# A change to a kernel

A Trainium2 kernel in raw Bass. Each change is traced through the code before it is run; then its result is given, and at the end why.

## The inputs

From the reference program:

~~~python
kernel_name = 'mk_seq_postln_d1_jaxref_r8_af33ec'
_drawn_inputs = setup_inputs
def setup_inputs(seed: int=0):
    np.random.seed(seed)
    _w = jnp.asarray
    def _L0_attn_setup():
        import jax, jax.numpy as jnp
        import numpy as np
        B, S, D = (4, 512, 128)
        key = jax.random.key(seed)
        ks = jax.random.split(key, 7)
        scale = 1.0 / np.sqrt(D)
        return {'x': jax.random.normal(ks[0], (B, S, D), dtype=jnp.float32), 'W_in': jax.random.normal(ks[1], (D, D), dtype=jnp.float32) * scale, 'W_select': jax.random.normal(ks[2], (D, D), dtype=jnp.float32) * scale, 'W_gate': jax.random.normal(ks[3], (D, D), dtype=jnp.float32) * scale, 'W_out': jax.random.normal(ks[4], (D, D), dtype=jnp.float32) * scale, 'W_delta': jax.random.normal(ks[5], (D, D), dtype=jnp.float32) * scale, 'log_a': jax.random.normal(ks[6], (D,), dtype=jnp.float32) * 0.1}
    _L0_attn_in = _L0_attn_setup()
    def _L0_ffn_setup():
        import jax, jax.numpy as jnp
        import numpy as np
        TOPK = 8
        BN_EPS = 1e-05
        key = jax.random.key(seed)
        ks = jax.random.split(key, 5)
        b, n, d = (2, 128, 128)
        h, nk, kd = (8, 32, 128)
        ne = nk * nk
        scale = 0.02
        return {'inputs': jax.random.normal(ks[0], (b, n, d), jnp.float32), 'gamma': jnp.ones((d,), jnp.float32), 'beta': jnp.zeros((d,), jnp.float32), 'w_q': jax.random.normal(ks[1], (2 * h * kd, d), jnp.float32) * scale, 'keys': jax.random.normal(ks[2], (h, nk, 2, kd), jnp.float32) * scale, 'key_in': jax.random.normal(ks[3], (ne, d), jnp.float32) * scale, 'key_out': jax.random.normal(ks[4], (ne, d), jnp.float32) * scale}
    _L0_ffn_in = _L0_ffn_setup()
    _d = {'L0_attn_x': _L0_attn_in['x'], 'L0_attn_W_in': _L0_attn_in['W_in'], 'L0_attn_W_select': _L0_attn_in['W_select'], 'L0_attn_W_gate': _L0_attn_in['W_gate'], 'L0_attn_W_out': _L0_attn_in['W_out'], 'L0_attn_W_delta': _L0_attn_in['W_delta'], 'L0_attn_log_a': _L0_attn_in['log_a'], 'L0_ffn_gamma': _L0_ffn_in['gamma'], 'L0_ffn_beta': _L0_ffn_in['beta'], 'L0_ffn_w_q': _L0_ffn_in['w_q'], 'L0_ffn_keys': _L0_ffn_in['keys'], 'L0_ffn_key_in': _L0_ffn_in['key_in'], 'L0_ffn_key_out': _L0_ffn_in['key_out']}
    _x0 = _d['L0_attn_x']
    _d['L0_attn_x'] = jax.random.normal(jax.random.fold_in(jax.random.key(seed), 1), (4, 1024, 128), dtype=_x0.dtype)
    del _x0
    return _d
def setup_inputs(seed=0):
    import zlib
    import numpy as np
    out = dict(_drawn_inputs(seed))
    spreads = {'L0_ffn_gamma': (1.0, 0.6), 'L0_ffn_beta': (0.0, 0.8)}
    factors = {'L0_attn_log_a': 7.388,
     'L0_ffn_w_q': 8.0,
     'L0_ffn_keys': 8.0,
     'L0_ffn_key_in': 8.0,
     'L0_ffn_key_out': 8.0}
    for name, (base, spread) in spreads.items():
        noise = np.random.default_rng([zlib.crc32(name.encode()), seed]).standard_normal(out[name].shape)
        drawn = base * np.exp(spread * noise) if base else spread * noise
        out[name] = jnp.asarray(drawn.astype(out[name].dtype))
    for name, factor in factors.items():
        out[name] = (out[name] * factor).astype(out[name].dtype)
    return out
~~~

## The kernel

This version passes the check below. Parts that the changes do not touch are left out, as marked.

~~~python
from contextlib import ExitStack
import concourse.bass as bass
from concourse import mybir
ALU = mybir.AluOpType
ACT = mybir.ActivationFunctionType
AX_X = mybir.AxisListType.X
F32 = mybir.dt.float32
F16 = mybir.dt.float16
U16 = mybir.dt.uint16
U32 = mybir.dt.uint32
I32 = mybir.dt.int32
P = 128
LN_EPS = 1e-5
BN_EPS = 1e-5
W_SCALE = 2.0 ** 14
RANK = 4096.0
CODE_BASE = 128
EXP_CAP = 40.0
LAG = 3
def seqffn_kernel(nc, x, w_in, w_select, w_gate, w_out, w_delta, log_a, gamma, beta, w_q, keys,
                  key_in, key_out, out):
    B, S, D = x.shape
    H, NK, _, KD = keys.shape
    NE = NK * NK
    TOPK = 8
    T = B * S // P
    CH = 4
    CW = CH * P
    NCH = T // CH
    RING = 4
    ROW_CH = S // CW
    ROWS = 2 * H
    RH = 2 * H
    NCAND = 20
    SL = H * TOPK
    NS = T // 2
    SW = 2 * P
    NI, NJ = 64, 16
    JR = NJ // 2
    assert D == P and KD == P and NK == 32 and H == 8 and NE == NI * NJ
    x_v = x.rearrange("b (n p e) d -> p (b n) e d", p=P, e=2)
    out_v = out.rearrange("b (n p e) d -> p (b n) e d", p=P, e=2)
    with ExitStack() as ctx:
        def sb(name, shape, dt=F32):
            return ctx.enter_context(nc.sbuf_tensor(name, shape, dt))
        def sem(name):
            return ctx.enter_context(nc.semaphore(name))
        psum = ctx.enter_context(nc.psum_tensor("psum", [P, 8 * 512], F32))
        def bank(i):
            return psum[:, i * 512:(i + 1) * 512]
        ident = sb("ident", [P, P])
# ... lines 52 to 60 left out
        ko = sb("ko", [P, NJ, P])
        msim = sb("msim", [P, ROWS * NK])
        wq = sb("wq", [P, ROWS, P])
        arena = sb("arena", [P, 24576])
        WIDE = NCH * CW
        xT, zd, ln1 = (arena[:, i * WIDE:(i + 1) * WIDE].rearrange("p (c w) -> p c w", c=NCH) for i in range(3))
        tin, sel, gate, states, outg = (
            arena[:, 3 * WIDE + i * RING * CW:3 * WIDE + (i + 1) * RING * CW].rearrange("p (k w) -> p k w", k=RING)
            for i in range(5))
        st1 = sb("st1", [P, T, 6])
        mv1 = sb("mv1", [P, T, 2])
        rstd1 = sb("rstd1", [P, T])
        nmr1 = sb("nmr1", [P, T])
        x1 = sb("x1", [P, T, P])
        x1T = sb("x1T", [P, T * P])
        bst = sb("bst", [P, NCH, 6])
# ... lines 77 to 101 left out
        XW, YW = P * NI // 2, P * NJ // 2
# ... lines 103 to 106 left out
        AW = NJ * P
# ... lines 108 to 110 left out
        gl = arena[:, at_gl:at_gl + 4 * AW].rearrange("p (u j w) -> p u j w", u=4, j=NJ)
        zf = nat[:, 0:CH, :]
        st2 = sb("st2", [P, CH, 6])
        mv2 = sb("mv2", [P, CH, 2])
        rstd2 = sb("rstd2", [P, CH])
        nmr2 = sb("nmr2", [P, CH])
        outb = nat[:, CH:2 * CH, :]
        words16 = words[:, :, :, :].rearrange("p w h c -> p w (h c)").bitcast(U16).rearrange(
            "p w (c s) -> p w c s", s=2)
        picked16 = picked[:, :, :, :].rearrange("p w h k -> p w (h k)").bitcast(U16).rearrange(
            "p w (k s) -> p w k s", s=2)
        ex16 = ex[:, :].bitcast(U16).rearrange("p (c s) -> p s c", s=2)
        exk16 = exk[:, :, :].rearrange("p h k -> p (h k)").bitcast(U16).rearrange(
            "p (k s) -> p s k", s=2)
        b_xT, b_delta = (bank(0), bank(1)), (bank(2), bank(3))
        b_in, b_sel, b_gate = (bank(4), bank(7)), (bank(5), bank(2)), (bank(6), bank(3))
        b_decay, b_y1 = bank(0), bank(1)
        b_w, b_m = (bank(7), bank(6), bank(4), bank(4), bank(5)), bank(1)
        b_x1T = tuple(bank(i) for i in (0, 1, 2, 3))
        b_sim, b_p, b_g = (bank(0), bank(1)), 2, (bank(4), bank(5))
        b_lists = bank(7)[:, 0:256].bitcast(F16)
        y2 = psum[:, 6 * 512:8 * 512].rearrange("p (e w) -> p e w", e=2)[:, :, 256:512].rearrange(
            "p e (m d) -> p e m d", m=2)
        y_last = psum[:, 4 * 512:6 * 512].rearrange("p (e w) -> p e w", e=2)[:, :, 0:P]
        names = """iota_done ld_w ld_wout ld_keys ld_experts ld_rest ld_x0 ld_x1 ld_x2 ld_x3 ld_x4 ld_x5 ld_x6 ld_x7 c_ident c_iota
            c_misc w_trn w_evac m_mm m_evac c_cols c_nega
            xT_mm xT_evac z_delta z_out zc_done e_done ln_done sp_done z_in z_sel z_gate decay_done
            sel_one tin_done sel_done gate_done upd_done scan_done gated y1_mm x1_sum st1_done mv1_done sd1
            rstd1_done nmr1_done             nrm nrm_act x1T_mm x1T_evac bst_done bmv_done bsd_done bsd_inv bsc_half bsc_mu bsc_done
            xn_done sim_mm sims_ready vals_done idx_done ixf_done cand_done top_done dif_done ex_done
            lo_done code_done dt_done sgn_done hi_done picked_done exk_done codes_done z_done zinv_done
            wk_done whi_done wlo_done conv_done lists_mm lists_evac hoty_done hot_done
            p_mm p_evac g_mm gelu_done a_done a_tail y2_mm zf_done st2_done mv2_done sd2 rstd2_done nmr2_done
            out_done stored""".split()
        s = {n: sem(n) for n in names}
        W_GROUPS = ((0, 4), (4, 5), (5, 9), (9, 13), (13, 17))
        block = ctx.enter_context(nc.Block())
        def wait(eng, name, value):
            if value <= 0:
                return
            eng.wait_ge(s[name], value)
        def by_parity(cols):
            return cols.rearrange("d (m p e) -> d m e p", p=P, e=2)
        @block.sync
        def _(sp_eng):
            for c in range(NCH):
                sp_eng.dma_start(x1[:, c * CH:(c + 1) * CH, :].rearrange("p (m e) d -> p m e d", e=2),
                                 x_v[:, 2 * c:2 * c + 2]).then_inc(s[f"ld_x{c}"], 16)
                if c == 0:
# ... lines 160 to 180 left out
        def _(pool):
            pool.memset(ident[:, :], 0.0)
            pool.memset(ident16[:, :], 0.0)
            pool.memset(eps[:, :], LN_EPS).then_inc(s["c_misc"], 1)
            pool.wait_ge(s["c_misc"], 1)
            for m in (ident, ident16):
                pool.affine_select(out=m[:, :], in_=m[:, :], compare_op=ALU.not_equal, fill=1.0, base=0,
                                   pattern=[[-1, P]], channel_multiplier=1).then_inc(s["c_ident"], 1)
            pool.iota(iota_i[:, 0:NI], pattern=[[NJ, NI], [0, 2]], base=0, channel_multiplier=0)
            pool.iota(iota_i[:, NI:], pattern=[[1, NJ], [0, 2]], base=0, channel_multiplier=0).then_inc(s["c_iota"], 1)
            def update(c):
                k = c % RING
                wait(pool, "sel_done", c + 1)
                pool.tensor_scalar(sel[:, k], sel[:, k], 1.0, None, ALU.add).then_inc(s["sel_one"], 1)
                wait(pool, "sel_one", c + 1)
                wait(pool, "tin_done", c + 1)
                pool.tensor_tensor(tin[:, k], sel[:, k], tin[:, k], ALU.mult).then_inc(s["upd_done"], 1)
            for c in range(NCH):
                update(c)
            def candidate_sums(m):
                wait(pool, "vals_done", m * 2 + 2)
                wait(pool, "top_done", m)
                wait(pool, "dt_done", m)
                vx, vy = vals[:, 0], vals[:, 1]
                pool.tensor_tensor(cand[:, :, 0:8], vx[:, :, 0:1].to_broadcast([P, RH, 8]), vy, ALU.add)
                pool.tensor_tensor(cand[:, :, 8:12], vx[:, :, 1:2].to_broadcast([P, RH, 4]), vy[:, :, 0:4], ALU.add)
                pool.tensor_tensor(cand[:, :, 12:16].rearrange("p h (a b) -> p h a b", a=2),
                                   vx[:, :, 2:4].unsqueeze(3).to_broadcast([P, RH, 2, 2]),
                                   vy[:, :, 0:2].unsqueeze(2).to_broadcast([P, RH, 2, 2]), ALU.add)
                pool.tensor_tensor(cand[:, :, 16:20], vx[:, :, 4:8], vy[:, :, 0:1].to_broadcast([P, RH, 4]),
                                   ALU.add).then_inc(s["cand_done"], 1)
                wait(pool, "cand_done", m + 1)
                wait(pool, "ex_done", m)
                pool.tensor_tensor(dif[:, :, :], cand[:, :, :], cand[:, :, 0:1].to_broadcast([P, RH, NCAND]),
                                   ALU.subtract).then_inc(s["dif_done"], 1)
            def candidate_codes(m):
                wait(pool, "idx_done", m * 2 + 2)
                pool.tensor_copy(iyf[:, :, :], idx[:, 1])
                pool.tensor_scalar(ixf[:, :, :], idx[:, 0], float(CODE_BASE), float(NK), ALU.add, ALU.mult).then_inc(
                    s["ixf_done"], 1)
                wait(pool, "ixf_done", m + 1)
                wait(pool, "hi_done", m)
                iy = iyf[:, :, :]
                pool.tensor_tensor(code[:, :, 0:8], ixf[:, :, 0:1].to_broadcast([P, RH, 8]), iy, ALU.add)
                pool.tensor_tensor(code[:, :, 8:12], ixf[:, :, 1:2].to_broadcast([P, RH, 4]), iy[:, :, 0:4], ALU.add)
                pool.tensor_tensor(code[:, :, 12:16].rearrange("p h (a b) -> p h a b", a=2),
                                   ixf[:, :, 2:4].unsqueeze(3).to_broadcast([P, RH, 2, 2]),
                                   iy[:, :, 0:2].unsqueeze(2).to_broadcast([P, RH, 2, 2]), ALU.add)
                pool.tensor_tensor(code[:, :, 16:20], ixf[:, :, 4:8], iy[:, :, 0:1].to_broadcast([P, RH, 4]),
                                   ALU.add).then_inc(s["code_done"], 1)
            def over_eighth(m):
                wait(pool, "top_done", m + 1)
                wait(pool, "sgn_done", m)
                pool.tensor_tensor(above[:, :, :], cand[:, :, :], top[:, :, 7:8].to_broadcast([P, RH, NCAND]),
                                   ALU.subtract).then_inc(s["dt_done"], 1)
            def halves(m):
                wait(pool, "lists_mm", m)
                wait(pool, "wk_done", m + 1)
                flat = wk[:, :, :].rearrange("p h k -> p (h k)")
                pool.tensor_copy(lists[:, 2, :], flat).then_inc(s["whi_done"], 1)
                wait(pool, "whi_done", m + 1)
                pool.tensor_tensor(lists[:, 3, :], flat, lists[:, 2, :], ALU.subtract).then_inc(s["wlo_done"], 1)
            def weigh(m):
                wait(pool, "p_evac", m * 2 + 2)
                wait(pool, "gelu_done", (m // 2 + 1) * JR)
                for r in range(4):
                    js = slice(4 * r, 4 * r + 4)
                    pool.tensor_tensor(gl[:, m % 4, js], pn[:, m % 3, js], gl[:, m % 4, js],
                                       ALU.mult).then_inc(s["a_done"], 1)
            for m in range(NS + 1):
                if m < NS:
# ... lines 252 to 262 left out
        def _(act):
# ... lines 264 to 266 left out
            act.dma_start(nat[:, 4, :], w_out).then_inc(s["ld_wout"], 16)
            def weights_out(g):
                lo, hi = W_GROUPS[g]
                act.wait_ge(s["w_trn"], g + 1)
                act.activation(trn[:, lo:hi, :], b_w[g][:, 0:(hi - lo) * P], ACT.Copy,
                               scale=0.25 if g == 1 else 1.0).then_inc(s["w_evac"], 1)
            act.wait_ge(s["ld_rest"], 48)
            act.activation(a_base[:, :], cols[:, 0:1], ACT.Sigmoid).then_inc(s["c_cols"], 1)
            act.wait_ge(s["c_cols"], 1)
            act.mul(neg_a[:, :], a_base[:, :], -1.0).then_inc(s["c_nega"], 1)
            weights_out(0)
            weights_out(1)
            for c in range(NCH + 1):
                if c < NCH:
                    wait(act, "z_delta", c + 1)
                    act.activation(zd[:, c], b_delta[c % 2], ACT.Copy).then_inc(s["z_out"], 1)
                if c >= 1:
                    wait(act, "zc_done", c)
                    act.activation(ln1[:, c - 1], ln1[:, c - 1], ACT.Exp).then_inc(s["e_done"], 1)
            weights_out(2)
            for c in range(NCH):
                wait(act, "e_done", c + 1)
                act.activation(ln1[:, c], ln1[:, c], ACT.Ln, bias=1.0).then_inc(s["ln_done"], 1)
            act.wait_ge(s["m_mm"], 1)
            act.activation(msim[:, :], b_m, ACT.Copy).then_inc(s["m_evac"], 1)
            act.wait_ge(s["c_nega"], 1)
            for c in range(NCH):
                k = c % RING
                wait(act, "z_sel", c + 1)
                wait(act, "upd_done", c + 1 - RING)
                act.activation(sel[:, k], b_sel[c % 2], ACT.Tanh, scale=0.5).then_inc(s["sel_done"], 1)
                wait(act, "z_in", c + 1)
                wait(act, "scan_done", c + 1 - RING)
                act.activation(tin[:, k], b_in[c % 2], ACT.Tanh).then_inc(s["tin_done"], 1)
                wait(act, "z_gate", c + 1)
                wait(act, "gated", c + 1 - RING)
                act.activation(gate[:, k], b_gate[c % 2], ACT.Tanh, scale=0.5).then_inc(s["gate_done"], 1)
                wait(act, "sp_done", c + 1)
                wait(act, "scan_done", c)
                act.activation(b_decay, zd[:, c], ACT.Exp, scale=neg_a[:, 0:1]).then_inc(s["decay_done"], 1)
            for g in range(3, 5):
                weights_out(g)
            act.wait_ge(s["mv1_done"], 6)
            act.wait_ge(s["c_misc"], 1)
            act.activation(rstd1[:, :], mv1[:, :, 1], ACT.Sqrt, bias=eps[:, 0:1]).then_inc(s["sd1"], 1)
            def norm_here(c):
                act.wait_ge(s["nmr1_done"], 1)
                for n in range(c * CH, (c + 1) * CH):
                    end = act.activation(x1[:, n, :], x1[:, n, :], ACT.Identity, bias=nmr1[:, n:n + 1],
                                         scale=rstd1[:, n:n + 1])
                end.then_inc(s["nrm_act"], 1)
            for c in range(NCH):
                if c % 2 == 0 and c < 6:
                    norm_here(c + 1)
                wait(act, "x1T_mm", c + 1)
                act.activation(x1T[:, c * CW:(c + 1) * CW], b_x1T[c % RING], ACT.Copy).then_inc(s["x1T_evac"], 1)
            act.wait_ge(s["bmv_done"], 1)
            act.activation(bsd[:, :], bmv[:, 1:2], ACT.Sqrt, bias=eps[:, 0:1]).then_inc(s["bsd_done"], 1)
            act.wait_ge(s["bsc_done"], 1)
            act.wait_ge(s["x1T_evac"], NCH)
            def normed(m):
                wait(act, "sim_mm", m * 2)
                act.activation(xn[:, :, :].rearrange("d t (g e) -> d t g e", e=2),
                               x1T[:, m * SW:(m + 1) * SW].rearrange("d (e t g) -> d t g e", e=2, t=2),
                               ACT.Identity, bias=bsc[:, 1:2], scale=bsc[:, 0:1]).then_inc(s["xn_done"], 1)
            def sims_out(m):
                for t in range(2):
                    wait(act, "sim_mm", m * 2 + (t + 1))
                    wait(act, "idx_done", m * 2 - 3 + t)
                    act.activation(sims[:, m % 2, t].rearrange("p r k -> p (r k)"), b_sim[t], ACT.Copy).then_inc(
                        s["sims_ready"], 1)
            def exps(m):
                wait(act, "dif_done", m + 1)
                wait(act, "lo_done", m)
                act.activation(ex[:, :], dif[:, :, :].rearrange("p h c -> p (h c)"), ACT.Exp).then_inc(s["ex_done"], 1)
            def low_halves(m):
                wait(act, "ex_done", m + 1)
                wait(act, "picked_done", m)
                act.activation(words16[:, :, :, 0], ex16, ACT.Copy).then_inc(s["lo_done"], 1)
            def signs(m):
                wait(act, "dt_done", m + 1)
                wait(act, "hi_done", m)
                act.activation(sgn[:, :], above[:, :, :].rearrange("p h c -> p (h c)"), ACT.Sign).then_inc(s["sgn_done"], 1)
            def convert(m):
                wait(act, "codes_done", m + 1)
                wait(act, "lists_mm", m)
                act.activation(lists[:, 0:2, :], codes[:, :, :], ACT.Copy).then_inc(s["conv_done"], 1)
            def lists_out(m):
                wait(act, "lists_mm", m + 1)
                wait(act, "hot_done", m * 2)
                act.activation(listsT[:, :, :].rearrange("p f t -> p (f t)"), b_lists, ACT.Copy).then_inc(s["lists_evac"], 1)
            def p_out(m, hf):
                wait(act, "p_mm", m * 2 + hf + 1)
                if hf == 0:
                    wait(act, "a_done", (m - 2) * 4)
                src = psum[:, b_p * 512:(b_p + 2) * 512].rearrange("p (t g j) -> p j t g", t=2, j=NJ)
                dst = pn[:, m % 3].rearrange("p j (t g) -> p j t g", t=2)[:, :, :, 32 * hf:32 * hf + 32]
                act.activation(dst, src, ACT.Copy, scale=1.0 / W_SCALE).then_inc(s["p_evac"], 1)
            def gelus(q):
                wait(act, "y2_mm", q * 2 - 2)
                for r in range(JR):
                    wait(act, "g_mm", q * JR + (r + 1))
                    act.activation(gl[:, (2 * q) % 4:(2 * q) % 4 + 2, 2 * r:2 * r + 2, :].rearrange("p m j w -> p j m w"),
                                   b_g[r % 2].rearrange("p (j m w) -> p j m w", j=2, m=2), ACT.Gelu).then_inc(
                                       s["gelu_done"], 1)
            def spread2(q):
                wait(act, "mv2_done", q + 1)
                wait(act, "nmr2_done", q)
                wait(act, "out_done", q)
                act.activation(rstd2[:, :], mv2[:, :, 1], ACT.Sqrt, bias=eps[:, 0:1]).then_inc(s["sd2"], 1)
            def norm_out(q):
                wait(act, "nmr2_done", q + 1)
                wait(act, "stored", q * 16)
                for t in range(CH):
                    end = act.activation(outb[:, t, :], zf[:, t, :], ACT.Identity, bias=nmr2[:, t:t + 1],
                                         scale=rstd2[:, t:t + 1])
                end.then_inc(s["out_done"], 1)
            def spread2_half(u):
                n = slice(2 * u, 2 * u + 2)
                act.wait_ge(s["mv2_done"], NCH + u)
                act.wait_ge(s["out_done"], NCH - 1)
                act.activation(rstd2[:, n], mv2[:, n, 1], ACT.Sqrt, bias=eps[:, 0:1]).then_inc(s["sd2"], 1)
            def norm_out_half(u):
                act.wait_ge(s["nmr2_done"], NCH + u)
                act.wait_ge(s["stored"], 16 * (NCH - 1))
                for t in range(2 * u, 2 * u + 2):
                    end = act.activation(outb[:, t, :], zf[:, t, :], ACT.Identity, bias=nmr2[:, t:t + 1],
                                         scale=rstd2[:, t:t + 1])
                end.then_inc(s["out_done"], 1)
# ... lines 396 to 398 left out
            for m in range(NS + 1):
# ... lines 400 to 413 left out
                if m + 2 < NS:
                    normed(m + 2)
                if m % 2 and m < NS:
                    gelus(m // 2)
                if m >= 5 and m % 2:
                    spread2(m // 2 - 2)
                if m < NS:
                    signs(m)
                if m >= 6 and m % 2 == 0:
                    norm_out(m // 2 - 3)
                if m >= 1:
# ... lines 425 to 432 left out
        def _(dve):
            dve.wait_ge(s["c_iota"], 1)
            dve.tensor_copy(iota[:, :, :], iota_i[:, :, :]).then_inc(s["iota_done"], 1)
            def evac_x(c):
                wait(dve, "xT_mm", c + 1)
                dve.tensor_copy(by_parity(xT[:, c]), b_xT[c % 2].rearrange("d (m e p) -> d m e p", m=2, e=2)).then_inc(
                    s["xT_evac"], 1)
            def capped(c):
                wait(dve, "z_out", c + 1)
                dve.tensor_scalar(ln1[:, c], zd[:, c], EXP_CAP, None, ALU.min).then_inc(s["zc_done"], 1)
            def softplus(c):
                wait(dve, "ln_done", c + 1)
                dve.scalar_tensor_tensor(out=zd[:, c], in0=ln1[:, c], scalar=1e-4, in1=zd[:, c], op0=ALU.max,
                                         op1=ALU.max).then_inc(s["sp_done"], 1)
            def scan(c):
                k = c % RING
                wait(dve, "upd_done", c + 1)
                wait(dve, "decay_done", c + 1)
                wait(dve, "scan_done", c)
                dve.tensor_tensor_scan(states[:, k], b_decay, tin[:, k],
                                       0.0 if c % ROW_CH == 0 else states[:, k - 1, CW - 1:CW],
                                       ALU.mult, ALU.add).then_inc(s["scan_done"], 1)
            def gate_out(c):
                k = c % RING
                wait(dve, "gate_done", c + 1)
                wait(dve, "scan_done", c + 1)
                wait(dve, "y1_mm", c + 1 - RING)
                dve.scalar_tensor_tensor(out=outg[:, k], in0=gate[:, k], scalar=1.0, in1=states[:, k], op0=ALU.add,
                                         op1=ALU.mult).then_inc(s["gated"], 1)
            def add_y(c):
                wait(dve, "y1_mm", c + 1)
                mine = x1[:, c * CH:(c + 1) * CH, :]
                dve.tensor_tensor(mine, b_y1.rearrange("p (t d) -> p t d", t=CH), mine, ALU.add).then_inc(s["x1_sum"], 1)
                wait(dve, "x1_sum", c + 1)
                for t in range(CH):
                    dve.bn_stats(st1[:, c * CH + t, :], x1[:, c * CH + t, :]).then_inc(s["st1_done"], 1)
            for c in range(NCH + 1):
                if c < NCH:
                    evac_x(c)
                if c >= 1:
                    capped(c - 1)
            for c in range(NCH):
                softplus(c)
            for c in range(NCH + LAG):
                if c < NCH:
                    scan(c)
                    gate_out(c)
                if c >= LAG:
                    add_y(c - LAG)
            dve.wait_ge(s["st1_done"], T)
            dve.tensor_tensor(mv1[:, :, 0], st1[:, :, 1], st1[:, :, 4], ALU.add).then_inc(s["mv1_done"], 1)
            dve.tensor_tensor(mv1[:, :, 1], st1[:, :, 1], st1[:, :, 4], ALU.subtract).then_inc(s["mv1_done"], 1)
            dve.tensor_tensor(rstd1[:, :], st1[:, :, 2], st1[:, :, 5], ALU.add).then_inc(s["mv1_done"], 1)
            dve.wait_ge(s["mv1_done"], 3)
            dve.tensor_scalar(mv1[:, :, 0], mv1[:, :, 0], 0.5, None, ALU.mult).then_inc(s["mv1_done"], 1)
            dve.scalar_tensor_tensor(out=mv1[:, :, 1], in0=mv1[:, :, 1], scalar=0.25, in1=mv1[:, :, 1],
                                     op0=ALU.mult, op1=ALU.mult).then_inc(s["mv1_done"], 1)
            dve.wait_ge(s["mv1_done"], 5)
            dve.scalar_tensor_tensor(out=mv1[:, :, 1], in0=rstd1[:, :], scalar=1.0 / D, in1=mv1[:, :, 1],
                                     op0=ALU.mult, op1=ALU.add).then_inc(s["mv1_done"], 1)
            dve.wait_ge(s["sd1"], 1)
            dve.reciprocal(rstd1[:, :], rstd1[:, :]).then_inc(s["rstd1_done"], 1)
            dve.wait_ge(s["rstd1_done"], 1)
            dve.scalar_tensor_tensor(out=nmr1[:, :], in0=mv1[:, :, 0], scalar=-1.0, in1=rstd1[:, :],
                                     op0=ALU.mult, op1=ALU.mult).then_inc(s["nmr1_done"], 1)
            def norm_x1(c):
                for n in range(c * CH, (c + 1) * CH):
                    end = dve.tensor_scalar(x1[:, n, :], x1[:, n, :], mv1[:, n:n + 1, 0], rstd1[:, n:n + 1],
                                            ALU.subtract, ALU.mult)
                end.then_inc(s["nrm"], 1)
            def batch_stats(c):
                wait(dve, "x1T_evac", c + 1)
                dve.bn_stats(bst[:, c, :], b_x1T[c % RING]).then_inc(s["bst_done"], 1)
            for c in (0, 2):
                norm_x1(c)
            batch_stats(0)
            batch_stats(1)
            norm_x1(4)
            batch_stats(2)
            norm_x1(6)
            batch_stats(3)
            norm_x1(7)
            for c in range(4, NCH):
                batch_stats(c)
            dve.wait_ge(s["bst_done"], NCH)
            dve.bn_aggr(bmv[:, :], bst[:, :, :]).then_inc(s["bmv_done"], 1)
            dve.wait_ge(s["bsd_done"], 1)
            dve.reciprocal(bsd[:, :], bsd[:, :]).then_inc(s["bsd_inv"], 1)
            dve.wait_ge(s["bsd_inv"], 1)
            dve.tensor_tensor(bsc[:, 0:1], bsd[:, :], cols[:, 1:2], ALU.mult).then_inc(s["bsc_half"], 1)
            dve.wait_ge(s["bsc_half"], 1)
            dve.tensor_tensor(bsd[:, :], bsc[:, 0:1], bmv[:, 0:1], ALU.mult).then_inc(s["bsc_mu"], 1)
            dve.wait_ge(s["bsc_mu"], 1)
            dve.tensor_tensor(bsc[:, 1:2], cols[:, 2:3], bsd[:, :], ALU.subtract).then_inc(s["bsc_done"], 1)
            def greatest(m):
                for t in range(2):
                    wait(dve, "sims_ready", m * 2 + (t + 1))
                    wait(dve, "idx_done", m * 2 - 1 + t)
                    for r in range(ROWS):
                        p, h = r // H, r % H
                        end = dve.max(vals[:, p, t * H + h, :], sims[:, m % 2, t, r, :])
                    end.then_inc(s["vals_done"], 1)
            def indices(m):
                for t in range(2):
                    wait(dve, "vals_done", m * 2 + (t + 1))
                    for r in range(ROWS):
                        p, h = r // H, r % H
                        end = dve.max_index(idx[:, p, t * H + h, :], vals[:, p, t * H + h, :], sims[:, m % 2, t, r, :])
                    end.then_inc(s["idx_done"], 1)
            def top_sums(m):
                wait(dve, "cand_done", m + 1)
                for r in range(RH):
                    end = dve.max(top[:, r, :], cand[:, r, :])
                end.then_inc(s["top_done"], 1)
            def pack(m):
                wait(dve, "code_done", m + 1)
                wait(dve, "sgn_done", m + 1)
                wait(dve, "picked_done", m)
                dve.scalar_tensor_tensor(
                    out=words16[:, :, :, 1],
                    in0=sgn[:, :].unsqueeze(1).to_broadcast([P, 2, RH * NCAND]), scalar=RANK,
                    in1=code[:, :, :].rearrange("p h c -> p (h c)").unsqueeze(1).to_broadcast([P, 2, RH * NCAND]),
                    op0=ALU.mult, op1=ALU.add).then_inc(s["hi_done"], 1)
            def pick(m):
                wait(dve, "lo_done", m + 1)
                wait(dve, "hi_done", m + 1)
                for w in range(2):
                    for r in range(RH):
                        end = dve.max(picked[:, w, r, :], words[:, w, r, :])
                end.then_inc(s["picked_done"], 1)
            def weights_and_codes(m):
                wait(dve, "conv_done", m)
                wait(dve, "picked_done", m + 1)
                dve.tensor_copy(exk16, picked16[:, :, :, 0]).then_inc(s["exk_done"], 1)
                dve.tensor_scalar(codes[:, 0, :], picked16[:, 0, :, 1], NE - NJ, None, ALU.bitwise_and)
                wait(dve, "exk_done", m + 1)
                dve.reduce_sum(zsum[:, :], exk[:, :, :], AX_X).then_inc(s["z_done"], 1)
# ... lines 570 to 575 left out
                dve.scalar_tensor_tensor(out=wk[:, :, :], in0=exk[:, :, :], scalar=W_SCALE,
                                         in1=zinv[:, :].unsqueeze(2).to_broadcast([P, RH, TOPK]), op0=ALU.mult,
                                         op1=ALU.mult).then_inc(s["wk_done"], 1)
            def hots_of(m, hf):
                at = slice(32 * hf, 32 * hf + 32)
                def spread(f, n):
                    v = listsT[:, f, 64 * hf:64 * hf + 64].rearrange("p (g s) -> p g s", s=2)
                    return v.unsqueeze(2).to_broadcast([P, 32, n, 2])
# ... lines 584 to 590 left out
                dve.tensor_tensor(hotw[:, 0, at], hoty[:, at], spread(2, NJ), ALU.mult)
                dve.tensor_tensor(hotw[:, 1, at], hoty[:, at], spread(3, NJ), ALU.mult).then_inc(s["hot_done"], 1)
            def residual(q):
                wait(dve, "out_done", q)
                wait(dve, "y2_mm", q * 2 + 2)
                dve.tensor_tensor(zf.rearrange("p (m e) d -> p m e d", e=2), y2.rearrange("p e m d -> p m e d"),
                                  x1[:, q * CH:(q + 1) * CH, :].rearrange("p (m e) d -> p m e d", e=2),
                                  ALU.add).then_inc(s["zf_done"], 1)
                wait(dve, "zf_done", q + 1)
                for t in range(CH):
# ... lines 601 to 606 left out
            def scales(q):
                wait(dve, "sd2", q + 1)
                dve.reciprocal(rstd2[:, :], rstd2[:, :]).then_inc(s["rstd2_done"], 1)
                wait(dve, "rstd2_done", q + 1)
                dve.scalar_tensor_tensor(out=nmr2[:, :], in0=mv2[:, :, 0], scalar=-1.0, in1=rstd2[:, :],
                                         op0=ALU.mult, op1=ALU.mult).then_inc(s["nmr2_done"], 1)
            for m in range(NS + 1):
                if m < NS:
# ... lines 615 to 629 left out
            def last_residual(u):
                n = slice(2 * u, 2 * u + 2)
                dve.wait_ge(s["out_done"], NCH - 1)
                dve.wait_ge(s["y2_mm"], NS - 1 + u)
                dve.tensor_tensor(zf[:, n, :], y2[:, :, 0] if u == 0 else y_last, x1[:, T - 4 + 2 * u:T - 2 + 2 * u, :],
                                  ALU.add).then_inc(s["zf_done"], 1)
                dve.wait_ge(s["zf_done"], NCH + u)
                for t in range(2 * u, 2 * u + 2):
# ... lines 638 to 643 left out
            def last_scales(u):
                n = slice(2 * u, 2 * u + 2)
                dve.wait_ge(s["sd2"], NCH + u)
                dve.reciprocal(rstd2[:, n], rstd2[:, n]).then_inc(s["rstd2_done"], 1)
                dve.wait_ge(s["rstd2_done"], NCH + u)
                dve.scalar_tensor_tensor(out=nmr2[:, n], in0=mv2[:, n, 0], scalar=-1.0, in1=rstd2[:, n],
                                         op0=ALU.mult, op1=ALU.mult).then_inc(s["nmr2_done"], 1)
            residual(NCH - 2)
            dve.wait_ge(s["gelu_done"], NCH * JR)
            for hf in range(2):
# ... lines 654 to 658 left out
                dve.tensor_tensor(a, pn[:, (NS - 1) % 3].rearrange("p j (t g) -> p j t g", t=2)[:, :, :, at], a,
                                  ALU.mult).then_inc(s["a_tail"], 1)
            for u in range(2):
                last_residual(u)
                last_scales(u)
        @block.tensor
        def _(pe):
            def weights(g):
                lo, hi = W_GROUPS[g]
                for n in range(lo, hi):
                    end = pe.transpose(b_w[g][:, (n - lo) * P:(n - lo + 1) * P], nat[:, n, :], ident[:, :])
                end.then_inc(s["w_trn"], 1)
            def turn_x(c):
                wait(pe, f"ld_x{c}", 16)
                wait(pe, "xT_evac", c - 1)
                for t in range(CH):
                    end = pe.transpose(b_xT[c % 2][:, t * P:(t + 1) * P], x1[:, c * CH + t, :], ident[:, :])
                end.then_inc(s["xT_mm"], 1)
            def project_delta(c):
                wait(pe, "xT_evac", c + 1)
                wait(pe, "z_out", c - 1)
                pe.matmul(b_delta[c % 2], trn[:, 0, :], xT[:, c], start=True, stop=True).then_inc(s["z_delta"], 1)
            def project(c):
                for n, to, done, used in ((2, b_sel, "z_sel", "sel_done"), (1, b_in, "z_in", "tin_done"),
                                          (3, b_gate, "z_gate", "gate_done")):
                    wait(pe, used, c - 1)
                    pe.matmul(to[c % 2], trn[:, n, :], xT[:, c], start=True, stop=True).then_inc(s[done], 1)
            def project_out(c):
                wait(pe, "gated", c + 1)
                wait(pe, "x1_sum", c)
                for t in range(CH):
                    end = pe.matmul(b_y1[:, t * P:(t + 1) * P], by_parity(outg[:, c % RING])[:, t // 2, t % 2],
                                    trn[:, 4, :], start=True, stop=True)
                end.then_inc(s["y1_mm"], 1)
            pe.wait_ge(s["c_ident"], 2)
            turn_x(0)
            pe.wait_ge(s["ld_w"], 64)
            weights(0)
            pe.wait_ge(s["ld_wout"], 16)
            weights(1)
            pe.wait_ge(s["w_evac"], 1)
            for c in range(NCH):
                if c + 1 < NCH:
                    turn_x(c + 1)
                project_delta(c)
            pe.wait_ge(s["ld_keys"], 16 * 3)
            weights(2)
            pe.wait_ge(s["w_evac"], 3)
            for r in range(ROWS):
                p, h = r // H, r % H
                end = pe.matmul(b_m[:, r * NK:(r + 1) * NK], wq[:, r, :],
                                trn[:, 5 + 2 * (h // 4) + p, (h % 4) * NK:(h % 4 + 1) * NK], start=True, stop=True)
            end.then_inc(s["m_mm"], 1)
            pe.wait_ge(s["z_out"], NCH)
            for c in range(NCH):
                project(c)
                if c == LAG:
                    pe.wait_ge(s["m_evac"], 1)
                if c >= LAG:
                    project_out(c - LAG)
            for c in range(NCH - LAG, NCH):
                project_out(c)
            pe.wait_ge(s["ld_experts"], 16 * 4)
            pe.wait_ge(s["tin_done"], NCH)
            pe.wait_ge(s["sel_done"], NCH)
            for g in range(3, 5):
                weights(g)
            for c in range(NCH):
                if c in (1, 3, 5):
                    wait(pe, "nrm_act", c // 2 + 1)
                else:
                    wait(pe, "nrm", (1, 0, 2, 0, 3, 0, 4, 5)[c])
                wait(pe, "bst_done", c + 1 - RING)
                for t in range(CH):
                    end = pe.transpose(b_x1T[c % RING][:, t * P:(t + 1) * P], x1[:, c * CH + t, :], ident[:, :])
                end.then_inc(s["x1T_mm"], 1)
            pe.wait_ge(s["x1T_evac"], NCH)
            def scores(m):
                wait(pe, "xn_done", m + 1)
                for t in range(2):
                    wait(pe, "sims_ready", m * 2 - 1 + t)
                    pe.matmul(b_sim[t], xn[:, t], msim[:, :], start=True, stop=True).then_inc(s["sim_mm"], 1)
            def lists_turned(m):
                wait(pe, "conv_done", m + 1)
                wait(pe, "wlo_done", m + 1)
                wait(pe, "lists_evac", m)
                for f in range(4):
                    end = pe.transpose(b_lists[:, f * P:(f + 1) * P], lists[:, f, :], ident16[:, :])
                end.then_inc(s["lists_mm"], 1)
# ... lines 748 to 760 left out
            def experts_in(q):
                tokens = x1T[:, q * CW:(q + 1) * CW].rearrange("d (m e p) -> d e m p", m=2, e=2)
                for r in range(JR):
                    wait(pe, "gelu_done", q * JR + r - 1)
                    for b in range(2):
                        for e in range(2):
                            end = pe.matmul(b_g[r % 2][64 * e:64 * e + 64, b * SW:(b + 1) * SW],
                                            trn[:, 9 + r, 64 * b:64 * b + 64], tokens[:, e], start=True, stop=True)
                    end.then_inc(s["g_mm"], 1)
            def experts_out(m):
                wait(pe, "zf_done", m // 2)
                for j in range(NJ):
                    if m < NS - 1:
                        wait(pe, "a_done", m * 4 + j // 4 + 1)
                    else:
                        pe.wait_ge(s["a_tail"], 2)
                    for e in range(2):
                        rows = slice(64 * e, 64 * e + 64)
                        end = pe.matmul(y2[:, e, m % 2] if m < NS - 1 else y_last[:, e], gl[rows, m % 4, j, :], ko[rows, j, :], start=(j == 0),
                                        stop=(j == NJ - 1))
                end.then_inc(s["y2_mm"], 1)
# ... lines 782 to 804 left out
_INS = ['L0_attn_x', 'L0_attn_W_in', 'L0_attn_W_select', 'L0_attn_W_gate', 'L0_attn_W_out', 'L0_attn_W_delta',
        'L0_attn_log_a', 'L0_ffn_gamma', 'L0_ffn_beta', 'L0_ffn_w_q', 'L0_ffn_keys', 'L0_ffn_key_in',
        'L0_ffn_key_out']
def kernel(**inputs):
# ... lines 809 to 814 left out
    for name in _INS:
        a = _np.ascontiguousarray(inputs[name])
        arrays[f"in_{name}_dram"] = a
        args.append(nc.dram_tensor(f"in_{name}_dram", a.shape, _mybir.dt.from_np(a.dtype), kind="ExternalInput").ap())
    shape = inputs['L0_attn_x'].shape
    args.append(nc.dram_tensor("out_0_dram", shape, _mybir.dt.float32, kind="ExternalOutput").ap())
# ... lines 821 to 824 left out
~~~

## The check

Each version is built for the chip and then run in the instruction-level simulator with its race detector on. The run must end, and the outputs must be finite and agree with the reference within bounds. A version can fail by a data race, a semaphore race, a deadlock, NaN or inf, wrong values, a read of memory that it has not written, or a refusal by the build. The simulator fills memory that was never written with NaN and refuses most reads of bytes that still belong to an earlier tile.

## Change 1, to the kernel above

~~~diff
--- before.py
+++ after.py
@@ -16,7 +16,7 @@
 RANK = 4096.0
 CODE_BASE = 128
 EXP_CAP = 40.0
-LAG = 3
+LAG = 2
 def seqffn_kernel(nc, x, w_in, w_select, w_gate, w_out, w_delta, log_a, gamma, beta, w_q, keys,
                   key_in, key_out, out):
     B, S, D = x.shape
@@ -123,9 +123,9 @@
         exk16 = exk[:, :, :].rearrange("p h k -> p (h k)").bitcast(U16).rearrange(
             "p (k s) -> p s k", s=2)
         b_xT, b_delta = (bank(0), bank(1)), (bank(2), bank(3))
-        b_in, b_sel, b_gate = (bank(4), bank(7)), (bank(5), bank(2)), (bank(6), bank(3))
-        b_decay, b_y1 = bank(0), bank(1)
-        b_w, b_m = (bank(7), bank(6), bank(4), bank(4), bank(5)), bank(1)
+        b_in, b_sel, b_gate = (bank(4), bank(7)), (bank(5), bank(2)), (bank(6), bank(6))
+        b_decay, b_y1 = bank(0), (bank(1), bank(3))
+        b_w, b_m = (bank(7), bank(6), bank(3), bank(4), bank(5)), bank(1)
         b_x1T = tuple(bank(i) for i in (0, 1, 2, 3))
         b_sim, b_p, b_g = (bank(0), bank(1)), 2, (bank(4), bank(5))
         b_lists = bank(7)[:, 0:256].bitcast(F16)
@@ -135,8 +135,8 @@
         names = """iota_done ld_w ld_wout ld_keys ld_experts ld_rest ld_x0 ld_x1 ld_x2 ld_x3 ld_x4 ld_x5 ld_x6 ld_x7 c_ident c_iota
             c_misc w_trn w_evac m_mm m_evac c_cols c_nega
             xT_mm xT_evac z_delta z_out zc_done e_done ln_done sp_done z_in z_sel z_gate decay_done
-            sel_one tin_done sel_done gate_done upd_done scan_done gated y1_mm x1_sum st1_done mv1_done sd1
-            rstd1_done nmr1_done             nrm nrm_act x1T_mm x1T_evac bst_done bmv_done bsd_done bsd_inv bsc_half bsc_mu bsc_done
+            sel_tanh tin_done sel_done gate_done upd_done scan_done gated y1_mm x1_sum st1_done mv1_done sd1
+            rstd1_done nmr1_done             nrm nrm_act nrm_pool x1T_mm x1T_evac bst_done bmv_done bsd_done bsd_inv bsc_half bsc_mu bsc_done
             xn_done sim_mm sims_ready vals_done idx_done ixf_done cand_done top_done dif_done ex_done
             lo_done code_done dt_done sgn_done hi_done picked_done exk_done codes_done z_done zinv_done
             wk_done whi_done wlo_done conv_done lists_mm lists_evac hoty_done hot_done
@@ -191,12 +191,16 @@
             def update(c):
                 k = c % RING
                 wait(pool, "sel_done", c + 1)
-                pool.tensor_scalar(sel[:, k], sel[:, k], 1.0, None, ALU.add).then_inc(s["sel_one"], 1)
-                wait(pool, "sel_one", c + 1)
                 wait(pool, "tin_done", c + 1)
                 pool.tensor_tensor(tin[:, k], sel[:, k], tin[:, k], ALU.mult).then_inc(s["upd_done"], 1)
             for c in range(NCH):
                 update(c)
+            pool.wait_ge(s["rstd1_done"], 1)
+            for c in (6, 7):
+                for n in range(c * CH, (c + 1) * CH):
+                    end = pool.tensor_scalar(x1[:, n, :], x1[:, n, :], mv1[:, n:n + 1, 0], rstd1[:, n:n + 1],
+                                             ALU.subtract, ALU.mult)
+                end.then_inc(s["nrm_pool"], 1)
             def candidate_sums(m):
                 wait(pool, "vals_done", m * 2 + 2)
                 wait(pool, "top_done", m)
@@ -287,23 +291,26 @@
             for c in range(NCH):
                 wait(act, "e_done", c + 1)
                 act.activation(ln1[:, c], ln1[:, c], ACT.Ln, bias=1.0).then_inc(s["ln_done"], 1)
-            act.wait_ge(s["m_mm"], 1)
-            act.activation(msim[:, :], b_m, ACT.Copy).then_inc(s["m_evac"], 1)
             act.wait_ge(s["c_nega"], 1)
             for c in range(NCH):
                 k = c % RING
                 wait(act, "z_sel", c + 1)
                 wait(act, "upd_done", c + 1 - RING)
-                act.activation(sel[:, k], b_sel[c % 2], ACT.Tanh, scale=0.5).then_inc(s["sel_done"], 1)
+                act.activation(sel[:, k], b_sel[c % 2], ACT.Tanh, scale=0.5).then_inc(s["sel_tanh"], 1)
                 wait(act, "z_in", c + 1)
                 wait(act, "scan_done", c + 1 - RING)
                 act.activation(tin[:, k], b_in[c % 2], ACT.Tanh).then_inc(s["tin_done"], 1)
+                wait(act, "sel_tanh", c + 1)
+                act.activation(sel[:, k], sel[:, k], ACT.Identity, bias=1.0).then_inc(s["sel_done"], 1)
                 wait(act, "z_gate", c + 1)
                 wait(act, "gated", c + 1 - RING)
                 act.activation(gate[:, k], b_gate[c % 2], ACT.Tanh, scale=0.5).then_inc(s["gate_done"], 1)
                 wait(act, "sp_done", c + 1)
                 wait(act, "scan_done", c)
                 act.activation(b_decay, zd[:, c], ACT.Exp, scale=neg_a[:, 0:1]).then_inc(s["decay_done"], 1)
+                if c == 0:
+                    act.wait_ge(s["m_mm"], 1)
+                    act.activation(msim[:, :], b_m, ACT.Copy).then_inc(s["m_evac"], 1)
             for g in range(3, 5):
                 weights_out(g)
             act.wait_ge(s["mv1_done"], 6)
@@ -316,7 +323,7 @@
                                          scale=rstd1[:, n:n + 1])
                 end.then_inc(s["nrm_act"], 1)
             for c in range(NCH):
-                if c % 2 == 0 and c < 6:
+                if c in (0, 2):
                     norm_here(c + 1)
                 wait(act, "x1T_mm", c + 1)
                 act.activation(x1T[:, c * CW:(c + 1) * CW], b_x1T[c % RING], ACT.Copy).then_inc(s["x1T_evac"], 1)
@@ -462,7 +469,7 @@
             def add_y(c):
                 wait(dve, "y1_mm", c + 1)
                 mine = x1[:, c * CH:(c + 1) * CH, :]
-                dve.tensor_tensor(mine, b_y1.rearrange("p (t d) -> p t d", t=CH), mine, ALU.add).then_inc(s["x1_sum"], 1)
+                dve.tensor_tensor(mine, b_y1[c % 2].rearrange("p (t d) -> p t d", t=CH), mine, ALU.add).then_inc(s["x1_sum"], 1)
                 wait(dve, "x1_sum", c + 1)
                 for t in range(CH):
                     dve.bn_stats(st1[:, c * CH + t, :], x1[:, c * CH + t, :]).then_inc(s["st1_done"], 1)
@@ -509,10 +516,8 @@
             batch_stats(1)
             norm_x1(4)
             batch_stats(2)
-            norm_x1(6)
-            batch_stats(3)
-            norm_x1(7)
-            for c in range(4, NCH):
+            norm_x1(5)
+            for c in range(3, NCH):
                 batch_stats(c)
             dve.wait_ge(s["bst_done"], NCH)
             dve.bn_aggr(bmv[:, :], bst[:, :, :]).then_inc(s["bmv_done"], 1)
@@ -678,16 +683,17 @@
                 wait(pe, "xT_evac", c + 1)
                 wait(pe, "z_out", c - 1)
                 pe.matmul(b_delta[c % 2], trn[:, 0, :], xT[:, c], start=True, stop=True).then_inc(s["z_delta"], 1)
-            def project(c):
-                for n, to, done, used in ((2, b_sel, "z_sel", "sel_done"), (1, b_in, "z_in", "tin_done"),
-                                          (3, b_gate, "z_gate", "gate_done")):
-                    wait(pe, used, c - 1)
+            def project(c, which=(2, 1, 3)):
+                for n in which:
+                    to, done, used = {2: (b_sel, "z_sel", "sel_tanh"), 1: (b_in, "z_in", "tin_done"),
+                                      3: (b_gate, "z_gate", "gate_done")}[n]
+                    wait(pe, used, c if n == 3 else c - 1)
                     pe.matmul(to[c % 2], trn[:, n, :], xT[:, c], start=True, stop=True).then_inc(s[done], 1)
             def project_out(c):
                 wait(pe, "gated", c + 1)
-                wait(pe, "x1_sum", c)
+                wait(pe, "x1_sum", c - 1)
                 for t in range(CH):
-                    end = pe.matmul(b_y1[:, t * P:(t + 1) * P], by_parity(outg[:, c % RING])[:, t // 2, t % 2],
+                    end = pe.matmul(b_y1[c % 2][:, t * P:(t + 1) * P], by_parity(outg[:, c % RING])[:, t // 2, t % 2],
                                     trn[:, 4, :], start=True, stop=True)
                 end.then_inc(s["y1_mm"], 1)
             pe.wait_ge(s["c_ident"], 2)
@@ -703,14 +709,17 @@
                 project_delta(c)
             pe.wait_ge(s["ld_keys"], 16 * 3)
             weights(2)
+            pe.wait_ge(s["z_out"], NCH)
+            project(0)
             pe.wait_ge(s["w_evac"], 3)
+            project(1, (2, 1))
             for r in range(ROWS):
                 p, h = r // H, r % H
                 end = pe.matmul(b_m[:, r * NK:(r + 1) * NK], wq[:, r, :],
                                 trn[:, 5 + 2 * (h // 4) + p, (h % 4) * NK:(h % 4 + 1) * NK], start=True, stop=True)
             end.then_inc(s["m_mm"], 1)
-            pe.wait_ge(s["z_out"], NCH)
-            for c in range(NCH):
+            project(1, (3,))
+            for c in range(2, NCH):
                 project(c)
                 if c == LAG:
                     pe.wait_ge(s["m_evac"], 1)
@@ -720,14 +729,16 @@
                 project_out(c)
             pe.wait_ge(s["ld_experts"], 16 * 4)
             pe.wait_ge(s["tin_done"], NCH)
-            pe.wait_ge(s["sel_done"], NCH)
+            pe.wait_ge(s["sel_tanh"], NCH)
             for g in range(3, 5):
                 weights(g)
             for c in range(NCH):
-                if c in (1, 3, 5):
+                if c in (1, 3):
                     wait(pe, "nrm_act", c // 2 + 1)
+                elif c in (6, 7):
+                    wait(pe, "nrm_pool", c - 5)
                 else:
-                    wait(pe, "nrm", (1, 0, 2, 0, 3, 0, 4, 5)[c])
+                    wait(pe, "nrm", (1, 0, 2, 0, 3, 4)[c])
                 wait(pe, "bst_done", c + 1 - RING)
                 for t in range(CH):
                     end = pe.transpose(b_x1T[c % RING][:, t * P:(t + 1) * P], x1[:, c * CH + t, :], ident[:, :])
~~~

### Trace

1. Hunks in order.
- `LAG` goes from 3 to 2.
- `b_gate` becomes bank 6 twice, `b_y1` becomes banks 1 and 3, and `b_w[2]` moves from bank 4 to bank 3.
- `sel_one` is replaced by `sel_tanh`, and `nrm_pool` is added.
- Pool loses its add of 1 and gains the normalisation of `x1` chunks 6 and 7.
- ACT gains an Identity with bias 1.0 on `sel`. The `msim` evacuation moves after the decay of chunk 0.
- ACT norms chunks 1 and 3 only. `add_y` reads `b_y1[c % 2]`. DVE norms chunks 0, 2, 4 and 5.
- `project` takes `which`. The gate waits on `c` and sel waits on `sel_tanh`. `project_out` waits for `x1_sum` at `c - 1`.
- PE runs `weights(2)`, then the `z_out` wait, `project(0)`, part of `project(1)`, the `b_m` matmuls, and the rest.
- The late PE waits use `sel_tanh`, `nrm_act`, `nrm_pool` and `nrm`.

2. `LAG` = 2. PE runs c = 2..7 with `project_out(0..5)`, then `range(6, 8)` gives 6 and 7. That is eight `y1_mm` increments. DVE runs c = 0..9, with `add_y(0..7)`. `gate_out(4)` waits `y1_mm` 1, which `project_out(0)` supplies at PE c = 2. The counts agree.

3. Gate in one bank. PE writes bank 6 for chunk c after `wait(pe, used, c if n == 3 else c - 1)`, that is `gate_done` >= c, meaning chunk c-1 has been read. For c = 0 there is no wait, and bank 6 last held `weights(1)`. ACT's `weights_out(1)` precedes its z_out copies in a strict FIFO queue, and `pe.wait_ge(s["z_out"], NCH)` comes before `project(0)`. Closed.

4. Does the gate wait make a cycle? `project(1, (3,))` needs `gate_done` 1, so ACT must run the gate of chunk 0, which needs `z_gate` 1 from `project(0)`. ACT's later wait `m_mm` 1 is met by matmuls issued before `project(1, (3,))`. Those need `w_evac` 3, from `weights_out(2)`, ahead of the Ln loop. Chunk 7 needs `gate_done` 7, and ACT's gate of chunk 6 needs `gated` 3, which DVE reaches before it waits for any `y1_mm` value. No cycle appears.

5. `b_y1`. Bank 1 holds `b_m` until `m_evac` 1, which PE waits for at c == 2, before `project_out(0)`. Bank 3 is first used by `project_out(1)`, after `w_evac` 3. Chunk c waits `x1_sum` >= c-1, so chunk c-2's bank has been read. For c = 7 that is 6, covering chunk 5. Closed.

6. `b_w[2]` in bank 3. Who used bank 3 last? `b_delta = (bank(0), bank(1)), (bank(2), bank(3))` assigns `b_delta` banks 2 and 3. Chunks 1, 3, 5 and 7 of `project_delta` write bank 3. Their reader is ACT: `act.activation(zd[:, c], b_delta[c % 2], ACT.Copy).then_inc(s["z_out"], 1)`.

7. The last trips on PE: `project_delta(6)` waits `z_out` 5, and `project_delta(7)` waits `xT_evac` 8 and `z_out` 6, then writes all 512 columns of bank 3 and increments `z_delta` to 8. Next come `pe.wait_ge(s["ld_keys"], 16 * 3)` and `weights(2)`. Group 2 is (5, 9), four 128x128 transposes over columns 0 to 511 of bank 3. The new `pe.wait_ge(s["z_out"], NCH)` stands after `weights(2)`.

8. ACT's copy of chunk 7 waits `z_delta` 8 and makes `z_out` 8. What orders it before the transposes? PE knows only `z_out` >= 6 there, the reads of chunks 0 to 5. `ld_keys` is a load of input; its issuing lines are partly left out. A load tied to `z_out` 8 is not shown in any printed line. `weights` itself has no wait. The transposes therefore follow the matmul in PE order while ACT reads the same bank and the same quadrants. Before the change group 2 used bank 4, which nothing else held then, so the missing wait did no harm.

9. Could ACT's order help? `weights_out(2)` comes after all z_out copies, but that orders only the read of the transposes, not their write. The write may overlap or precede the chunk 7 read. In the Trainium skill, the PSUM page says a TensorE write and a ScalarE access to one bank and quadrant at once is a collision, to be guarded by semaphore per bank and quadrant. If the transposes land first, `zd` chunk 7 would hold transposed `keys` instead of the delta projection. The conflict is open.

10. Remaining places. For `project(0)` and `project(1, (2, 1))`: bank 5 is fresh, bank 4 is fresh, bank 2 is freed by `z_out` 8, and bank 7 was evacuated under `w_evac` 1. `b_m` in bank 1 follows `xT_evac` 8. These close.

11. `sel`: tanh makes `sel_tanh` c+1, ACT waits on that before the in-place Identity, and Pool multiplies after `sel_done` and `tin_done`. The bank can be released at `sel_tanh`, since Identity reads SBUF. The ring reuse waits `upd_done` c-3. A bias of 1.0 is already used by the Ln activation in the kernel. Pool's new `tensor_scalar` touches SBUF only (`x1`, `mv1`, `rstd1`).

12. Pool norms 6 and 7 wait `rstd1_done` 1, which follows `sd1` and `mv1_done` 6, so all sums, means and reciprocals are ready. DVE makes `nrm` 1, 2, 3, 4 for chunks 0, 2, 4, 5, matching the list (1, 0, 2, 0, 3, 4). `nrm_act` reaches 2 and `nrm_pool` 1 and 2 match c - 5. DVE's `batch_stats(2)` needs only `x1T_evac` 3, so moving `norm_x1(5)` after it makes no cycle: PE c = 4 needs `nrm` 3, already made, and `bst_done` 1. Late `weights(3)` and `weights(4)` use banks 4 and 5 after `tin_done` 8 and `sel_tanh` 8. All close.

13. The one fault is the move of `b_w[2]` to bank 3: the PE transposes of `weights(2)` are unordered with ACT's read of `b_delta` chunk 7. The wait that would cover it comes one line too late. It is met early in the run and on the ordinary schedule, since PE proceeds directly while ACT has yet to copy. Wrong values could follow, but the race detector should stop at the unordered pair first. The forecast is a data race on PSUM bank 3.

Verdict before the run: it fails with a data race (chance of passing: 4 in 100).

### Result

The version failed with a data race.

~~~text
PsumBankConflict: PSUM bank conflict (core 0): Activation READ(psum) and the earlier PE WRITE(psum) both use PSUM bank 3, partitions 0-31, and nothing orders them: the earlier instruction is PE instruction #49 and engine Activation is only synchronized with PE instructions through #45.
Prior Instruction I-4369 :  PE Matmult out=[dt.float32@psum_set+1920:[[4096, 128], [1, 128]]] in=[dt.float32@ident_set:[[128, 128], [1, 128]], dt.float32@nat_set+1024:[[2176, 128], [1, 128]]] start_tensor_calc=True stop_tensor_calc=True is_transpose=True tile_size=(128, 128) tile_position=(0, 0)  update:S[w_trn]++1
Current Instruction I-694 : ACT Activation wait:S[z_delta]>=8 out=[dt.float32@arena_set+7680:[[24576, 128], [1, 512]]] in=[dt.float32@psum_set+1536:[[4096, 128], [1, 512]], 0, 1, 0] func=ActivationFunctionType.Copy  update:S[z_out]++1
~~~

## Trying a fix

Steps 6 to 9 found this fault. PE #45 is `project_delta(7)`, which supplies ACT's `z_delta` >= 8. PE #49 is the fourth transpose of `weights(2)`, at 1920 = 1536 + 384 in bank 3. `z_out` 8 must be awaited before group 2.

~~~diff
--- before.py
+++ after.py
@@ -709,6 +709,6 @@
                 project_delta(c)
             pe.wait_ge(s["ld_keys"], 16 * 3)
+            pe.wait_ge(s["z_out"], NCH)
             weights(2)
-            pe.wait_ge(s["z_out"], NCH)
             project(0)
             pe.wait_ge(s["w_evac"], 3)
~~~

`z_out` 8 follows ACT's last read of bank 3, so all four transposes now come after it. The wait makes no cycle: those copies need only `z_delta` and the earlier groups, and `weights_out(2)` comes later in ACT. Later reuse of bank 3 follows `w_evac` 3, and `project(0)` still follows `z_out` 8. The remaining risk is a hidden second fault in the reordered projections or Pool's normalisation, whose counts appear to agree. Chance of passing: 90 in 100.

The patched version passed the check.

The pass confirms that `z_out` 8 before `weights(2)` cures the fault and meets no deadlock; the patched version was not run on a chip. PE gives up overlapping these transposes with ACT's last copies; the rest of the change stays, its hunks not tested alone. The forecast's "those copies need only `z_delta` and the earlier groups" is false: ACT's loop also has `wait(act, "zc_done", c)` between copies, which DVE's `capped` supplies.

## Why change 1 failed

Two engines on one PSUM bank and quadrant need an order between them; the message applies that rule, and the PSUM page of the Trainium skill gives the same one for hardware. Before the change, bank 4 for group 2 was the protection. A chip would be at risk too (not run): a collision error with wrong reads, or transposed weights copied as chunk 7.

The trace in hindsight. The forecast before the first run was right. Steps 6 to 8 decided it, and step 9 added the bank rule and that ACT's queue order protects only the later evacuation. Step 8 leaned on left-out lines for the `ld_keys` load, and step 13 guessed at timing; the message shows the transposes issued first in that run, with no order to ACT. The closings of steps 2 to 5 and 10 to 12 are supported by the patched version's pass, on the simulator only.

To carry over. When a PSUM bank is given to another producer, find the last accesses to it by other engines in the same quadrants and check that something orders them before the new write: a wait ahead of it in the writer's queue, or a chain of waits through other engines. A wait placed after the write does not order it.
